# A change to a kernel

A Trainium2 kernel in raw Bass. Each change is traced through the code before it is run; then its result is given, and at the end why.

## The inputs

From the reference program:

~~~python
kernel_name = 'mk_adaln_ffn_d2_seqx_r4_59dd1c'
~~~

The reference program's inputs, by name, type and shape:

~~~text
x: float32 [8, 256, 512]
itok_Bx257_0_4111: int32 [8, 257]
itok_B_37_3939: int32 [8]
itok_B_0_6: int32 [8]
L0_cond_Wq: float32 [512, 512]
L0_cond_Wk: float32 [256, 512]
L0_cond_Wv: float32 [256, 512]
L0_cond_Wo: float32 [512, 512]
L0_cond_q_norm_scale: float32 [64]
L0_cond_k_norm_scale: float32 [64]
L0_cond_k_blocks: float32 [4112, 4, 16, 64]
L0_cond_v_blocks: float32 [4112, 4, 16, 64]
L0_ffn_gate_w: float32 [8, 512]
L0_ffn_W: float32 [512, 512]
L0_ffn_atoms: float32 [64, 4096]
L0_ffn_expert_atom_weights: float32 [8, 64]
L0_ffn_importance: float32 [8, 4096]
L0_ffn_mask_idx: int32 [4096]
L1_cond_W: float32 [512, 512]
L1_cond_A: float32 [8, 16, 512]
L1_cond_Bm: float32 [8, 512, 16]
L1_cond_scalings: float32 [8]
L1_ffn_gate_w: float32 [512, 8]
L1_ffn_fc1_w: float32 [8, 512, 512]
L1_ffn_fc1_b: float32 [8, 512]
L1_ffn_fc2_w: float32 [8, 512, 512]
L1_ffn_fc2_b: float32 [8, 512]
L1_ffn_alpha: float32 [8]
~~~

## The kernel

This version passes the check below. Parts that the changes do not touch are left out, as marked.

~~~python
import numpy as np
import concourse.bass as bass
from concourse import mybir
from contextlib import ExitStack
F32 = mybir.dt.float32
BF16 = mybir.dt.bfloat16
I32 = mybir.dt.int32
ALU = mybir.AluOpType
ACT = mybir.ActivationFunctionType
AX = mybir.AxisListType.X
P = 128
NB, T, D = 8, 256, 512
N = NB * T
NT = N // P
KC = D // P
NH, NG, HD = 8, 4, 64
# ... lines 17 to 28 left out
NE = 8
# ... lines 30 to 36 left out
CELLS = D * D
MW = 3
DX = D + 4
# ... lines 40 to 44 left out
def words(region, off, dims, dt=F32, parts=P):
    n = int(np.prod(dims))
    a = region[0:parts, off:off + n]
    if dt != F32:
        a = a.bitcast(dt)
    if len(dims) == 1:
        return a
    names = "abcd"[:len(dims)]
    return a.rearrange(f"p ({' '.join(names)}) -> p {' '.join(names)}",
                       **{c: int(d) for c, d in zip(names[1:], dims[1:])})
def program(nc, d):
    ctx = ExitStack()
    with ctx:
# ... lines 58 to 63 left out
        R1 = sb("R1", [P, 16384])
        R2 = sb("R2", [P, 16384])
        R3 = sb("R3", [P, NT * DX])
        R4 = sb("R4", [P, NT * DX])
        zero = words(R1, 0, [2048])
        wq = words(R1, 2048, [KC, D])
        tabq_a = words(R1, 4096, [NT, HD])
# ... lines 71 to 78 stand in the diff
        hits = words(R3, 2112, [NC, 3, NB * SW])
        jrow_i = words(R3, 6500, [NJ], I32)
        win = words(R3, 7012, [NB, SB])
        eqk = words(R3, 7276, [NB, 9])
# ... lines 83 to 90 left out
        wkv = words(R2, 0, [KC, D])
        mark_w = words(R2, 5632, [2])
        tabk_a = words(R2, 5888, [NT, HD])
        tabk_b = words(R2, 6912, [NT, HD])
        imp = words(R2, 7936, [ST, NE])
        wgt = words(R2, 15872, [ST, NE + 1])
# ... lines 97 to 103 stand in the diff
        nrm = [words(R2, 14336 + KD * s, [KD]) for s in range(2)]
        sq = [words(R2, 14848 + KD * s, [KD]) for s in range(2)]
        sin_t = words(R2, 15360, [NT, HD // 2])
        cos_t = words(R2, 15872, [NT, HD // 2])
        k_t = [words(R2, 1024 * s, [2, NJ]) for s in range(2)]
        q_in = words(R2, 2048, [2, D])
        q_t = [words(R2, 3072 + 1024 * s, [4, T]) for s in range(2)]
        msk_s = [words(R2, 12800 + KW * s, [KW]) for s in range(4)]
        prob = [words(R2, 5888 + KW * s, [KW]) for s in range(4)]
        prob_t = [words(R2, base, [4, NJ // P - 1, P]) for base in (7424, 14336)]
        mask = words(R2, 8960, [2, KW])
        beyond = words(R2, 9728, [NJ])
        o_t = [words(R2, base, [KC, P]) for base in (10240, 15872)]
        stage = [words(R2, 10752 + 1024 * s, [1024]) for s in range(2)]
# ... lines 118 to 120 left out
        m_w = words(R1, 0, [KC, NE, D])
        a_rows = words(R3, 0, [NT, DX])
# ... lines 123 to 128 left out
        fc1 = words(R2, 0, [KC, NE, D])
        fc2 = words(R1, 0, [KC, NE, D])
# ... lines 131 to 141 left out
        x2_rows = words(R4, 0, [NT, DX])
# ... lines 143 to 157 left out
        first = sb("first", [P, NB])
# ... lines 159 to 161 left out
        part = sb("part", [P, 4])
        iot = sb("iot", [P, 64], I32)
        iof = sb("iof", [P, 64])
# ... lines 165 to 190 left out
        root = sb("root", [P, 2, NG])
# ... lines 192 to 232 left out
        ps = ctx.enter_context(nc.psum_tensor("ps", [P, 8, 512], F32))
        rows_d = nc.dram_tensor("rows", [ROWS, DX], F32, kind="Internal").ap()
# ... lines 235 to 239 left out
            a = ps[:, b, 0:n]
            if len(dims) == 1:
                return a
            return a.rearrange("p (a b) -> p a b", b=int(dims[-1]))
# ... lines 244 to 254 stand in the diff
        S4 = {name: [sem(f"{name}_{i}") for i in range(4)] for name in ("x_in", "p1k")}
        def wait(eng, semaphore, value):
            if not isinstance(value, int) or value > 0:
                eng.wait_ge(semaphore, value)
        USES = {"open": ("p0", "p1", "q0", "k0", "k1"),
                "first": ("q1", "p0", "p1", "ct", "q0", "k0", "k1"),
                "mid": ("a0", "q1", "h0", "p0", "a1", "p1", "h1", "q0", "k0", "k1", "rt"),
                "last": ("a0", "q1", "h0", "a1", "h1", "rt", "a2"),
                "after": ("h2", "rt")}
        NO, NF, NM, NL = (len(USES[k]) for k in ("open", "first", "mid", "last"))
        def uses(B):
            kind = "open" if B < 0 else "first" if B == 0 else "mid" if B < NB - 1 else "last" if B < NB else "after"
            base = 0 if B < 0 else NO if B == 0 else NO + NF + NM * (min(B, NB - 1) - 1) + (NL if B == NB else 0)
            return {x: base + n for n, x in enumerate(USES[kind])}
# ... lines 269 to 275 left out
                end = eng.value_load(end_i[0:1, e:e + 1], min_val=0, max_val=ROWS - P * NE)
                eng.dma_start(rows_d[bass.ds(end, P), :].rearrange("p (h n) -> p h n", h=2),
                              zrow[:].unsqueeze(1).broadcast_to([P, 2, DX // 2])).then_inc(S["zrows"], 16)
# ... lines 279 to 289 stand in the diff
                    (adapt_i[:], d["adapter"].partition_broadcast(P)),
                    (scal_bc[:], d["scal"].partition_broadcast(P)),
                    (alpha_bc[:], d["alpha"].partition_broadcast(P)),
                    (ms_i[:], d["mask_idx"].rearrange("(p t) -> p t", t=ST)),
# ... lines 294 to 311 stand in the diff
            xs_end = rows_d[NE * REGION:ROWS, :].rearrange("(p a) n -> p a n", p=P)
            def zero_cells(n):
                sp.dma_start(mb[:, 2048 * n:2048 * (n + 1)], zero).then_inc(S["zdone"], 16)
            for t in range(NT):
                sp.wait_ge(S["p1o"], t + 1)
# ... lines 317 to 324 stand in the diff
                sp.dma_start(stage[m % 2], mst[:, KC - 1 - m // 4, 1024 * (m % 4):1024 * (m % 4 + 1)]).then_inc(S2["mstage"][m % 2], 16)
            sp.wait_ge(S["pre_w"], 1)
            for k in range(KC):
                for x in range(2):
# ... lines 329 to 347 stand in the diff
                if b in (1, 2):
                    e = 4 * (b - 1)
                    sp.dma_start(xs_end[:, e:e + 4, :], zero[:, 0:DX].unsqueeze(1).broadcast_to([P, 4, DX])).then_inc(S["zdone"], 16)
                for m in range(2, 6) if b == 5 else range(6, 10) if b == 6 else ():
                    sp.wait_ge(S["m_done"], m - 1)
                    fetch_m(m)
            for m in range(10, 16):
                sp.wait_ge(S["m_done"], m - 1)
                fetch_m(m)
            def expert_io(load, read, meta_read):
# ... lines 358 to 361 left out
                def following(i, slots):
                    rows = rows_of(2 * i + 2, slots)
                    sp.wait_ge(meta_read, i + 1)
                    for s in slots:
                        sp.wait_ge(read[s], i + 1)
                        fetch(rows[s], s)
                rows = rows_of(0)
                for s in range(2):
                    fetch(rows[s], s)
# ... lines 371 to 378 left out
            for _ in expert_io(S2["l_in"], S2["l_tx"], S["l_mt"]):
# ... lines 380 to 406 left out
            next(io)
            sp.dma_start(b2_bc, d["b2"].partition_broadcast(P)).then_inc(S["b2_d"], 16)
            for _ in io:
                pass
        @block.gpsimd
        def _(po):
            po.iota(iot[:, 0:32], [[1, 32]], base=0, channel_multiplier=0)
            po.iota(iot[:, 32:33], [[0, 1]], base=0, channel_multiplier=1)
            po.iota(tile_ii, [[1, NTILE]], base=0, channel_multiplier=0)
            po.iota(jrow_i, [[1, NJ]], base=-WIN, channel_multiplier=0)
# ... lines 417 to 420 left out
            po.affine_select(out=ident[:], in_=ident[:], compare_op=ALU.not_equal, fill=1.0, base=0,
                             pattern=[[-1, P]], channel_multiplier=1)
            po.drain().then_inc(S["consts"], 1)
            po.memset(zero, 0.0)
# ... lines 425 to 430 left out
            po.affine_select(out=tri[:], in_=tri[:], compare_op=ALU.is_gt, fill=0.0, base=0,
                             pattern=[[1, P]], channel_multiplier=-1)
            po.affine_select(out=band[:], in_=band[:], compare_op=ALU.is_gt, fill=1.0, base=0,
                             pattern=[[1, KW]], channel_multiplier=-1)
            po.drain()
            po.affine_select(out=band[:], in_=band[:], compare_op=ALU.is_ge, fill=1.0, base=WIN,
                             pattern=[[-1, KW]], channel_multiplier=1)
# ... lines 438 to 445 stand in the diff
            po.dma_start(raw_w1, d["w1"].rearrange(chunked, p=P)).then_inc(S["raw_dma"], 16)
            po.dma_start(raw_b, d["b_o"].rearrange(chunked, p=P)).then_inc(S["raw_dma"], 16)
            def old_rows(b):
                for c in range(2):
                    col = c * NB + b
                    po.indirect_dma_start(out=kv[b % 2][:, c, :], out_offset=None, in_=d["kv_pool"],
                                          in_offset=bass.IndirectOffsetOnAxis(ap=old_idx[:, col:col + 1], axis=0)
                                          ).then_inc(S2["kvc"][b % 2], 16)
            def new_rows(b):
                po.wait_ge(S["idx_n"], 1 if b < 2 else 2 if b < 5 else 3)
                for c in (2, 3):
                    col = c * NB + b
                    po.indirect_dma_start(out=kv[b % 2][:, c, :], out_offset=None, in_=d["new_kv"],
                                          in_offset=bass.IndirectOffsetOnAxis(ap=new_idx[:, col:col + 1], axis=0)
                                          ).then_inc(S2["kvd"][b % 2], 16)
            def scales(b):
                po.wait_ge(S["q_ss"], 2 * b + 2)
# ... lines 463 to 476 left out
                po.drain().then_inc(S["q_nw"], 1)
            def over_rows(b):
                po.wait_ge(S2["kvc"][b % 2], 32 * (b // 2 + 1))
                for c in range(2):
                    col = c * NB + b
                    po.indirect_dma_start(out=kv[b % 2][:, c, :], out_offset=None, in_=d["new_kv"],
                                          in_offset=bass.IndirectOffsetOnAxis(ap=new_idx[:, col:col + 1], axis=0),
                                          bounds_check=N - 1, oob_is_err=False).then_inc(S2["kvd"][b % 2], 16)
            def send(rows, t, c, done):
                po.indirect_dma_start(out=rows_d,
                                      out_offset=bass.IndirectOffsetOnAxis(ap=slot_i[:, c, t:t + 1], axis=0),
                                      in_=rows[:, t, :], in_offset=None).then_inc(done, 16)
            def cells(t):
                if t:
                    po.wait_ge(S["mscat"], 16 * t)
                po.indirect_dma_start(out=d["m_buf"],
# ... lines 493 to 497 left out
            for s in range(4):
                po.wait_ge(S4["p1k"][s], 16 * (NT // 4))
# ... lines 500 to 508 left out
            po.wait_ge(S["zdone"], 16 * 9)
            for b in range(1, NB):
# ... lines 511 to 514 left out
                if b + 1 < NB:
                    po.wait_ge(S["s_pv"], 4 * b)
# ... lines 517 to 523 left out
                for n in range(4):
                    if b >= 2:
                        if n == 0:
                            po.wait_ge(S["r_slot"], b - 1)
                        send(a_rows, 2 * b - 4 + n // 2, n % 2, S["xs_sc"])
# ... lines 529 to 535 left out
            po.wait_ge(S["zdone"], 16 * 11)
            for b in (NB - 2, NB - 1):
                po.wait_ge(S["r_slot"], b + 1)
                for t in (2 * b, 2 * b + 1):
                    if t == NT - 1:
                        po.wait_ge(S["e_row"], 2)
                    for c in range(2):
                        send(a_rows, t, c, S["xs_sc"])
# ... lines 544 to 557 left out
            for b in range(NB):
# ... lines 559 to 563 left out
                for t in (2 * b, 2 * b + 1):
                    for c in range(2):
                        send(x2_rows, t, c, S["x2_sc"])
# ... lines 567 to 572 left out
        def _(pe):
            def chunks(out, lhs, rhs, first=True, last=True):
                for k in range(KC):
                    m = pe.matmul(out, lhs(k), rhs(k), start=(k == 0 and first), stop=(k == KC - 1 and last))
                return m
            def turn4(out, src):
                for k in range(KC):
                    m = pe.transpose(out[:, k * P:(k + 1) * P], src[:, k * P:(k + 1) * P], ident[:])
                return m
# ... lines 582 to 599 stand in the diff
                wait(pe, bc, at[f"q{qt}"])
                turn4(ps[:, 0, :], q_in[:, qt, :]).then_inc(bk, 1)
            def turn_k(at, p, s):
                wait(pe, bc, at[f"k{p}"])
                turn_k4(ps[:, 0, :], s, p).then_inc(bk, 1)
            def dots(B, j, s):
                wait(pe, S["s_mx"], 16 * B + 2 * j - 2)
                for u in (2 * j, 2 * j + 1):
                    qt, h = u // NH, HEADS[u % NH]
                    g = h // 2
                    base, p, jj = 64 * (g % 2), g // 2, (g // 2) * 2 + h % 2
                    pe.matmul(ps[:, 2 + u % 4, 0:KW], q_t[s][base:base + 64, jj, qt * P:(qt + 1) * P],
                              k_t[s][base:base + 64, p, qt * P:qt * P + KW], start=True, stop=True).then_inc(S["s_dot"], 1)
            def turn_p(B, u):
                wait(pe, S["s_sc"], 16 * B + u + 1)
                wait(pe, S["s_pe"], 16 * B + u - 1)
                for c in range(3):
                    m = pe.transpose(ps[:, 6 + u % 2, c * P:(c + 1) * P], prob[u % 4][:, c * P:(c + 1) * P], ident[:])
                m.then_inc(S["s_pt"], 1)
            def mix(B, m, s):
                qt = m // 2
                wait(pe, S["s_pe"], 16 * B + 4 * m + 4)
                if m % 2 == 0:
                    wait(pe, S["s_ot"], 2 * B + qt)
# ... lines 624 to 628 left out
                n.then_inc(S["s_pv"], 1)
            def half(x, b):
                lo, hi = (0, D // 2) if x[0] == "a" else (D // 2, DG)
                return chunks(ps[:, b, 0:hi - lo], lambda k: o_t[int(x[1]) % 2][:, k, :], lambda k: w_o[:, k, lo:hi])
            def project(at, x, outs):
                wait(pe, S["s_ot"], outs)
                wait(pe, bc, at[x])
                half(x, 0).then_inc(bk, 1)
            def cell_sums(at):
# ... lines 638 to 642 left out
                m.then_inc(bk, 1)
            def count(at, n):
# ... lines 645 to 648 left out
                pe.matmul(ps[:, 0, 2 * NE:4 * NE], ones[:], sel, start=True, stop=True).then_inc(bk, 1)
            def period(B, s, mid, first, last):
                at = uses(B)
                for j in range(NH):
                    if j == 0:
                        wait(pe, bc, uses(B - 1)["k1"] + 1)
# ... lines 655 to 657 left out
                    if j == 0 and not first:
                        project(at, "a0", 2 * B - 1)
                    if j == 1:
                        turn_q(at, 2 * B + 1)
                    if j == 2 and not last:
                        project_q(at, 2 * B + 2)
                    if j == 4 and not last:
                        project_q(at, 2 * B + 3)
                    if j == 4 and last:
                        project(at, "h1", 2 * B)
                    if j == 6 and not last:
                        turn_q(at, 2 * B + 2)
                    if j == 7 and not last:
                        turn_k(at, 1, 1 - s)
                    if j == 7 and last:
                        count(at, B)
                    for u in (2 * j - 2, 2 * j - 1):
                        if u >= 0 or not first:
                            turn_p(B if u >= 0 else B - 1, u % 16)
                    if j == 1 and not first:
# ... lines 678 to 680 left out
                    if j == 1 and not first:
                        project(at, "h0", 2 * B - 1)
                    if j == 3 and not first:
# ... lines 684 to 686 left out
                    if j == 5 and first:
                        cell_sums(at)
                    if j == 6 and not last:
                        pe.wait_ge(S2["kvd"][1 - s], 64 * ((B + 1) // 2 + 1))
# ... lines 691 to 693 left out
                    if j == 7 and last:
                        project(at, "a2", 2 * B + 1)
            opening = uses(-1)
            pe.wait_ge(S["w_q"], 16)
            pe.wait_ge(S["kv_nr"], NT - 7)
            project_q(opening, 0)
            pe.wait_ge(S["raw_dma"], 16 * 5)
            pe.wait_ge(S["kv_nr"], NT - 6)
            for k in range(KC):
                for x in range(2):
                    col = HD * (4 * (k // 2) + 2 * x + k % 2)
                    chunks(ps[HD * x:HD * (x + 1), 1, k * NE:(k + 1) * NE], lambda o: raw_wo[:, o, col:col + HD], lambda o: gate0[:, o, :])
                chunks(ps[:, 1, 64 + k * NE:64 + (k + 1) * NE], lambda o: raw_w1[:, o, k * P:(k + 1) * P],
                       lambda o: gate1[:, o, :])
            chunks(ps[:, 1, 128:128 + NE], lambda o: raw_b[:, o, :], lambda o: gate1[:, o, :])
# ... lines 709 to 713 left out
            pe.wait_ge(S["kv_nr"], NT)
# ... lines 715 to 721 left out
            pe.wait_ge(S2["kvd"][0], 64)
# ... lines 723 to 725 left out
            pe.wait_ge(S["att_w"], 16 * (2 * KC + 1))
            periods(pe, period)
            at = uses(NB)
# ... lines 729 to 732 left out
            pe.wait_ge(S["s_ot"], 2 * NB)
# ... lines 734 to 737 left out
            pe.wait_ge(S["m_done"], 16)
# ... lines 739 to 742 left out
            def layer0(i, now, after):
                es = [pe.value_load(ex_i[0:1, bass.ds(2 * i + s, 1)], min_val=0, max_val=NE - 1) for s in now]
                for s in now:
                    pe.wait_ge(S2["l_xt"][s], i + 1)
                    wait(pe, S2["l_ye"][s], i)
                    chunks(ps[:, 2 + s, :], lambda k: xs_t[s][:, k, :], lambda k: m_w[:, k, es[s], :]
# ... lines 749 to 769 left out
            def linear(i, first, more):
                for s in range(2):
                    pe.wait_ge(S2["c_xt"][s], i + 1)
                    wait(pe, S2["c_xe"][s], i)
                    if s == 1 and not first:
                        wait(pe, S["c_rtc"], i - 1)
                    chunks(ps[:, 2 + s, 0:P], lambda k: lora_a[:, k, :], lambda k: x1_t[s][:, k, :]).then_inc(S2["c_xa"][s], 1)
                for s in range(2):
                    wait(pe, S2["c_x2"][s], i)
                    chunks(ps[:, 4 + s, 0:D // 2], lambda k: x1_t[s][:, k, :], lambda k: w1_t[:, k, 0:D // 2], last=False)
                    if s == 1 and not first:
# ... lines 781 to 783 left out
                    chunks(ps[:, 6 + s, 0:DG - D // 2], lambda k: x1_t[s][:, k, :], lambda k: w1_t[:, k, D // 2:DG], last=False)
# ... lines 785 to 801 left out
            def layer1(i, now, after):
                es = [pe.value_load(ex_i[0:1, bass.ds(2 * i + s, 1)], min_val=0, max_val=NE - 1) for s in now]
                for s in now:
# ... lines 805 to 807 left out
                    for c in range(KC):
                        m = chunks(ps[:, 2 + s, c * P:(c + 1) * P], lambda k: fc1_s[s][:, k, c * P:(c + 1) * P],
# ... lines 810 to 813 left out
                for s in now:
                    pe.wait_ge(S2["k_hg"][s], i + 1)
                    wait(pe, S2["k_yb"][s], i)
                    chunks(ps[:, 6 + s, :], lambda k: h_t[s][:, k, :], lambda k: fc2[:, k, es[s], :]
# ... lines 818 to 825 left out
        def _(ac):
            chunked = "(k p) n -> p k n"
            ac.dma_start(wkv, d["wqkv_t"].rearrange(chunked, p=P)[:, :, D:2 * D]).then_inc(S["w_kv"], 16)
# ... lines 829 to 834 left out
            ac.wait_ge(S["mark_in"], 1)
            ac.activation(mark_w[:, 0:1], mark_w[:, 0:1], ACT.Exp).then_inc(S["mark_ok"], 1)
            ac.wait_ge(S["imp_d"], 16)
# ... lines 838 to 849 stand in the diff
                c.then_inc(S["kv_sq"], 1)
            def roots(n, xs):
                ac.wait_ge(S["rec"], n + 1)
                ac.activation(root[:, xs, :].rearrange(flat), rstd[:, xs, :].rearrange(flat), ACT.Sqrt
                              ).then_inc(S["root"], 1)
            def scaled(t):
                x = t % 2
                ac.wait_ge(S["rst"], t + 1)
                wait(ac, S["p1r"], t - 1)
                for h in range(NG):
                    ac.activation(nrm[x][:, h * HD:(h + 1) * HD], ps[:, t % 8, h * HD:(h + 1) * HD], ACT.Copy, scale=rstd[:, x, h:h + 1])
                wait(ac, S4["p1k"][t % 4], 16 * (t // 4))
                ac.activation(kv_out[t % 4][:, KD:D], ps[:, t % 8, KD:D], ACT.Copy).then_inc(S["kv_nr"], 1)
# ... lines 863 to 872 left out
            bk, bc = S["bk"], S["bc"]
# ... lines 874 to 876 left out
            def out_of(use, dst):
                wait(ac, bk, use + 1)
                copy_bank(0, dst).then_inc(bc, 1)
            def squares_q(at, t):
                wait(ac, S["q_nw"], t // 2)
                wait(ac, bk, at[f"p{t % 2}"] + 1)
                for h in range(NH):
                    c = ac.activation(sq_q[t % 2][:, h * HD:(h + 1) * HD], ps[:, 0, h * HD:(h + 1) * HD], ACT.Square,
                                      accum_out=ssq[:, t % 2 * NH + h:t % 2 * NH + h + 1])
                c.then_inc(S["q_ss"], 1)
            def row_low(at, x, t):
                wait(ac, bk, at[x] + 1)
                ac.activation(a_rows[:, t, 0:D // 2], ps[:, 0, 0:D // 2], ACT.Copy).then_inc(bc, 1)
            def expo(B, u):
                wait(ac, S["s_mx"], 16 * B + u + 1)
                wait(ac, S["s_pt"], 16 * B + u - 3)
                ac.activation(prob[u % 4], msk_s[u % 4], ACT.Exp, bias=nmx[:, u:u + 1], scale=-1.0,
                              accum_out=sums[:, u:u + 1]).then_inc(S["s_exp"], 1)
            def evac(B, u):
                wait(ac, S["s_pt"], 16 * B + u + 1)
                wait(ac, S["s_pv"], 4 * B + u // 4 - 1)
                ac.activation(prob_t[u // 4 % 2][:, u % 4].rearrange(flat), ps[:, 6 + u % 2, 0:KW], ACT.Copy).then_inc(S["s_pe"], 1)
            def q_out(at, qt, s):
                out_of(at[f"q{qt}"], q_t[s][:, :, qt * P:(qt + 1) * P])
            def k_out(at, p, s):
                out_of(at[f"k{p}"], k_t[s][:, p, :])
            def o_out(B, qt, read):
                wait(ac, bk, read)
                wait(ac, S["s_pv"], 4 * B + 2 * qt + 2)
                copy_bank(1, o_t[qt].rearrange(flat)).then_inc(S["s_ot"], 1)
# ... lines 907 to 933 stand in the diff
            opening = uses(-1)
            squares_q(opening, 0)
            ac.wait_ge(S["pre_w"], 1)
# ... lines 937 to 940 left out
            squares_q(opening, 1)
            q_out(opening, 0, 0)
            for p in range(2):
                k_out(opening, p, 0)
# ... lines 945 to 947 left out
            o_out(NB - 1, 1, uses(NB - 1)["h1"] + 1)
            ac.wait_ge(S["e_lg"], 1)
            ac.activation(a_rows[:, NT - 1, D // 2:D], ps[:, 2, 0:D // 2], ACT.Copy).then_inc(S["e_row"], 1)
            ac.wait_ge(S["e_in"], 2)
            ac.activation(a_rows[:, NT - 1, 0:D // 2], ps[:, 3, 0:D // 2], ACT.Copy).then_inc(S["e_row"], 1)
            zero_ends(ac, 1, range(NE // 2, NE))
            ac.wait_ge(S["xs_sc"], 32 * NT)
            ac.wait_ge(S["m_done"], 16)
# ... lines 956 to 985 left out
            def x2_out(i, s):
                ac.wait_ge(S2["c_h"][s], i + 1)
                ac.activation(x2_rows[:, 2 * i + s, 0:D // 2], ps[:, 4 + s, 0:D // 2], ACT.Copy)
                ac.wait_ge(S2["c_g"][s], i + 1)
                ac.activation(x2_rows[:, 2 * i + s, D // 2:D], ps[:, 6 + s, 0:D // 2], ACT.Copy)
# ... lines 991 to 1043 left out
        def _(ve):
            TT, TS, CP = ve.tensor_tensor, ve.tensor_scalar, ve.tensor_copy
# ... lines 1046 to 1075 left out
            TS(ang2, ang2, float(np.float32(np.pi / 2)), None, ALU.add).then_inc(S["rope_in"], 1)
            TS(mark_w[:, 0:1], part[:, 0:1], 1.25, -1.25 * (P - 1) / 2, ALU.mult, ALU.add).then_inc(S["mark_in"], 1)
# ... lines 1078 to 1119 left out
            def index_work():
# ... lines 1121 to 1139 left out
                TT(eqk, iof[:, 0:9].unsqueeze(1).broadcast_to([P, NB, 9]), carry[:].unsqueeze(2).broadcast_to([P, NB, 9]), ALU.is_equal)
# ... lines 1141 to 1147 left out
                TT(wr_tok, iof[:, 0:SW].unsqueeze(1).broadcast_to([P, NB, SW]), first[:].unsqueeze(2).broadcast_to([P, NB, SW]), ALU.add)
                ve.drain()
                TS(wr_tok, wr_tok, float(NBLK), None, ALU.is_lt)
# ... lines 1151 to 1155 left out
                TS(junk[:, 0:1], part[:, 0:1], 1.0, None, ALU.mult)
                TS(wr_tok, iof[:, 0:SW].unsqueeze(1).broadcast_to([P, NB, SW]), float(BLK), float(BLK), ALU.mult, ALU.add)
                ve.drain()
                TT(wr_tok, wr_tok, lo[:].unsqueeze(2).broadcast_to([P, NB, SW]), ALU.subtract)
                TS(ntf[0][:], iof[:, 0:NB], float(T), None, ALU.mult)
# ... lines 1161 to 1166 left out
                TS(fidx[:, 0:2], blk[:, 0:2], float(BLK), None, ALU.mult)
# ... lines 1168 to 1173 left out
                for b0, b1 in ((0, 2), (2, 5), (5, 8)):
# ... lines 1175 to 1195 left out
                    TS(bv, bv, -float(BLK), None, ALU.add)
# ... lines 1197 to 1200 left out
                    TS(fidx[:, 0:2, bs], found[:, 0:2, bs], -float(4 * N), float(4 * N), ALU.mult, ALU.add)
# ... lines 1202 to 1208 left out
            def sums_k(n, first, xs):
                ve.wait_ge(S["kv_sq"], first + xs[-1] + 1)
# ... lines 1211 to 1213 left out
                ve.reciprocal(rstd[:, sl], ss[:, sl]).then_inc(S["rec"], 1)
                ve.wait_ge(S["root"], n + 1)
                TT(rstd[:, sl], root[:, sl], root[:, sl], ALU.mult)
                ve.drain()
                TT(rstd[:, sl], rstd[:, sl], ss[:, sl], ALU.mult)
                ve.drain().then_inc(S["ssd"], len(xs))
                TS(rstd[:, sl], rstd[:, sl], -0.5, 1.5, ALU.mult, ALU.add)
                ve.drain()
                TT(rstd[:, sl], rstd[:, sl], root[:, sl], ALU.mult)
                ve.drain().then_inc(S["rst"], len(xs))
            def rope(src, ra, rb_, a, b, heads, t):
# ... lines 1225 to 1228 left out
                for y in range(2):
                    last = TT(bv[:, :, y], sv[:, :, 1 - y], b[:, t, y * hh:(y + 1) * hh].unsqueeze(1).broadcast_to([P, heads, hh]), ALU.mult)
                return last
            def rope_k(t):
                x = t % 2
                ve.wait_ge(S["kv_nr"], t + 1)
                rope(nrm[x], rk_a, rk_b, tabk_a, tabk_b, NG, t).then_inc(S["p1r"], 1)
                ve.drain()
                wait(ve, S4["p1k"][t % 4], 16 * (t // 4))
                TT(kv_out[t % 4][:, 0:KD], rk_a, rk_b, ALU.add).then_inc(S["p1o"], 1)
                ve.drain()
            def rope_q(t):
                ve.wait_ge(S["q_ss"], t + 1)
                rope(ps[:, 0, :], rq_a, rq_b, tabq_a, tabq_b, NH, t).then_inc(S["bc"], 1)
                ve.drain()
                if t > 1:
                    ve.wait_ge(S["bk"], uses(t // 2 - 1 - (1 - t % 2))[f"q{t % 2}"] + 1)
                TT(q_in[:, t % 2, :], rq_a, rq_b, ALU.add).then_inc(S["q_rp"], 1)
                ve.drain()
            def sparse_eq(first, last):
                if first == 0:
                    ve.wait_ge(S["mask_d"], 16)
                for c in range(first, last):
                    t = slice(4 * c, 4 * c + 4)
                    TT(eq_all[:, t], mask_bc.rearrange("p (s t) -> p t s", t=ST)[:, t], ms_f[:, t].unsqueeze(2).broadcast_to([P, 4, P]),
                       ALU.is_equal).then_inc(S["eqa"], 1)
            index = index_work()
# ... lines 1256 to 1264 stand in the diff
                else:
                    sums_k(n + 1, NT - 2, (0,))
                for x in range(2):
                    rope_k(2 * n + x)
# ... lines 1269 to 1276 stand in the diff
                TS(mark_w[:, 1:2], mark_w[:, 0:1], 1.8, None, ALU.mult)
                ve.wait_ge(S["delta"], 1)
                for x in range(2):
# ... lines 1280 to 1282 left out
            def move_cells():
                ve.wait_ge(S["bk"], uses(0)["ct"] + 1)
                sums_v = ps[:, 0, 0:ST * (NE + 1)].rearrange("p (t e) -> p t e", e=NE + 1)
                CP(tot[:], sums_v[:, :, 0:NE])
                TS(dup[:], sums_v[:, :, NE], mark_w[:, 1:2], None, ALU.is_ge).then_inc(S["bc"], 1)
                CP(cell_f[:], cell_i[:])
                ve.drain()
                TS(ms_f[:], cell_f[:], -1.0, float(CELLS), ALU.mult, ALU.add)
                ve.drain()
                TS(ms_f[:], ms_f[:], part[:, 0:1], None, ALU.add)
                ve.drain()
                TT(ms_f[:], ms_f[:], dup[:], ALU.mult)
                ve.drain()
                TT(cell_f[:], cell_f[:], ms_f[:], ALU.add)
                ve.drain()
                CP(cell_i[:], cell_f[:])
                ve.drain().then_inc(S["cell_ok"], 1)
            bk, bc = S["bk"], S["bc"]
# ... lines 1301 to 1305 left out
            def build_mask(qt):
                ve.scalar_tensor_tensor(mask[:, qt, :], beyond[:, qt * P:qt * P + KW], -BIG, band[:], ALU.mult, ALU.min)
                ve.drain()
            def tops(B, j):
                if j == 0:
                    ve.wait_ge(S["q_nw"], B + 1)
                    ve.memset(junk_a[:, 0:1], 0.0)
                wait(ve, S["s_dot"], 16 * B + 2 * j + 2)
                ve.memset(junk[:, j:j + 1], 0.0)
                if 16 * B + 2 * j - 2 > 0:
                    wait(ve, S["s_exp"], 16 * B + 2 * j - 2)
                    ve.memset(junk[:, 8 + j:9 + j], 0.0)
                for u in (2 * j, 2 * j + 1):
                    ve.tensor_tensor_reduce(out=msk_s[u % 4], in0=ps[:, 2 + u % 4, 0:KW], in1=mask[:, u // NH, :],
                                            scale=q_scale[:, B % 2, u:u + 1], scalar=3e38, op0=ALU.add, op1=ALU.min,
                                            accum_out=nmx[:, u:u + 1]).then_inc(S["s_mx"], 1)
            def scale(B, j):
                v = 2 * j
                wait(ve, S["s_exp"], 16 * B + v + 2)
                ve.reciprocal(rsum[:, v % NH:v % NH + 2], sums[:, v:v + 2])
                ve.drain()
                for u in (v, v + 1):
                    TS(prob[u % 4], prob[u % 4], rsum[:, u % NH:u % NH + 1], None, ALU.mult).then_inc(S["s_sc"], 1)
            def row_high(at, x, t, half):
                wait(ve, bk, at[x] + 1)
                CP(a_rows[:, t, D // 2:D], ps[:, 0, 0:D // 2])
                TS(lg[:, half, :], ps[:, 0, D // 2:DG - D // 2], 50.0, -50.0, ALU.min, ALU.max).then_inc(bc, 1)
            def add_cells():
                for m in range(16):
                    k, r = KC - 1 - m // 4, P * (m % 4)
                    for q in range(2):
                        if q == 0:
# ... lines 1338 to 1340 left out
                            ve.wait_ge(S2["mstage"][m % 2], 16 * (m // 2 + 1))
# ... lines 1342 to 1344 left out
                        if q == 1:
                            add.then_inc(S["m_done"], 1)
# ... lines 1347 to 1383 left out
            def place(rows, t, layer, pre, tot_b, done):
# ... lines 1385 to 1405 left out
                CP(rows[:, bass.ds(t, 2), D + 3], rr[:, 0, :])
                if layer == 0:
                    CP(rows[:, bass.ds(t, 2), D + 1], diff[:])
                else:
                    TT(rows[:, bass.ds(t, 2), D + 1:D + 3].rearrange("p t c -> p c t"), best2[:], al[:], ALU.mult)
                ve.drain().then_inc(S["r_slot"], 1)
                yield
            def place0(at, t):
                wait(ve, bk, at["rt"] + 1)
                ve.memset(junk[:, 3:4], 0.0)
                return place(a_rows, t, 0, ps[:, 0, 0:2 * NE], ps[:, 0, 2 * NE:4 * NE], (bc, 1))
# ... lines 1417 to 1420 left out
            def tiles():
# ... lines 1422 to 1426 left out
                step(TS(ntf[0][:], ntf[0][:], float(P - 1), None, ALU.add))
# ... lines 1428 to 1436 left out
                TS(ntf[3][:], ntf[2][:], -float(P), float(REGION), ALU.mult, ALU.add)
# ... lines 1438 to 1442 left out
                TS(ex_r[:, 0:NTILE], ex_f[:], -1.0, float(NE), ALU.mult, ALU.add)
                step(TT(ex_c[:], ex_c[:], ntf[3][:].unsqueeze(1).broadcast_to([P, NTILE, NE]), ALU.mult))
                step(red(ex_f[:], ex_c[:], ALU.add))
                step(ve.scalar_tensor_tensor(ex_f[:], tile_io[:], float(P), ex_f[:], ALU.mult, ALU.add))
# ... lines 1447 to 1450 left out
            def period(B, s, mid, first, last):
                at = uses(B)
                for j in range(NH):
                    if j or not first:
                        scale(B if j else B - 1, (j - 1) % NH)
                    if j == 2 and not first:
                        row_high(at, "h0", 2 * B - 2, 0)
                    if j == 5 and last:
# ... lines 1459 to 1482 stand in the diff
                        chosen = choose(0)
                        next(chosen)
                    if j == (6 if last else 7) and not first:
                        next(chosen)
                    if j == 7 and not first:
                        for _ in place0(at, 2 * B - 2):
                            pass
                    if j == 7 and last:
                        wait(ve, bk, at["a2"] + 1)
                        CP(a_rows[:, 2 * B, 0:D // 2], ps[:, 0, 0:D // 2]).then_inc(bc, 1)
                    if B == 5 and j >= 3 or B > 5:
                        next(adds, None)
            def mark(rows):
                TS(rows[:, :, D], iof[:, 0:NT], float(P), 1.0, ALU.mult, ALU.add)
                ve.drain()
                TS(rows[:, :, D], rows[:, :, D], part[:, 0:1], None, ALU.add)
                ve.memset(rows[:, :, D + 2], 0.0)
                ve.drain()
            ve.wait_ge(S["consts"], 2)
            TS(region0[:], iof[:, 0:NE], float(REGION), None, ALU.mult)
            TS(band[:], band[:], -BIG, None, ALU.mult)
            ve.drain()
            CP(run[:], region0[:])
            for s in range(4):
# ... lines 1507 to 1515 stand in the diff
            scale(NB - 1, NH - 1)
            row_high(at, "h2", NT - 2, 0)
            ve.wait_ge(S["e_in"], 1)
            TS(lg[:, 1, :], ps[:, 2, D // 2:DG - D // 2], 50.0, -50.0, ALU.min, ALU.max).then_inc(S["e_lg"], 1)
            for _ in choose(0):
                pass
            for _ in place0(at, NT - 2):
# ... lines 1523 to 1525 left out
            for _ in adds:
# ... lines 1527 to 1533 left out
            def tokens(i, test):
                TS(tok_f[:], meta[:, :, 0], 0.0, float(4 * N), ALU.is_equal, ALU.mult)
# ... lines 1536 to 1538 left out
            def layer0(i, slots, after):
# ... lines 1540 to 1552 left out
                for s in slots:
                    wait(ve, S2["l_st"][s], 16 * i)
                    CP(tok_i[:, s:s + 1], tok_f[:, s:s + 1])
                    ve.wait_ge(S2["l_mm"][s], i + 1)
                    TS(y_sb[s], ps[:, 2 + s, :], w_row[:, s:s + 1], None, ALU.mult).then_inc(S2["l_ye"][s], 1)
                ve.drain()
            take_meta(0, S2["l_in"], BOTH, S["l_mt"])
            mark(x2_rows)
            with ve.Fori(0, PAIRS - 2) as i:
                layer0(i, BOTH, BOTH)
            layer0(PAIRS - 2, BOTH, LAST)
            layer0(PAIRS - 1, LAST, ())
            for s in range(2):
                ve.wait_ge(S2["l_st"][s], 16 * ((NTILE + 1 - s) // 2))
            def make_x1(i, s):
# ... lines 1568 to 1575 left out
            def place1(i):
# ... lines 1577 to 1580 left out
                return place(x2_rows, 2 * i, 1, ps[:, 3, P:P + 2 * NE], ps[:, 3, P + 2 * NE:P + 4 * NE], (S["c_rtc"], 1))
            def routed(i):
# ... lines 1583 to 1585 left out
                for _ in choose(1):
                    pass
            def linear(i, first, more):
# ... lines 1589 to 1594 left out
                if not first:
                    routed(i - 1)
                    for _ in place1(i - 1):
# ... lines 1598 to 1605 left out
            for _ in place1(NT // 2 - 1):
# ... lines 1607 to 1647 left out
def kernel(**inputs):
# ... lines 1649 to 1654 left out
    wq = a["L0_cond_Wq"].reshape(2, 2, 2, HD, D).transpose(0, 2, 1, 3, 4).reshape(NH * HD, D)
    ins = {
        "x": x,
        "x_t": x.T,
        "wqkv_t": np.concatenate([wq, a["L0_cond_Wk"], a["L0_cond_Wv"]], 0).T,
# ... lines 1660 to 1676 left out
        "mask_idx": a["L0_ffn_mask_idx"],
# ... lines 1678 to 1702 left out
~~~

## The check

Each version is built for the chip and then run in the instruction-level simulator with its race detector on. The run must end, and the outputs must be finite and agree with the reference within bounds. A version can fail by a data race, a semaphore race, a deadlock, NaN or inf, wrong values, a read of memory that it has not written, or a refusal by the build. The simulator fills memory that was never written with NaN and refuses most reads of bytes that still belong to an earlier tile.

## Change 1, to the kernel above

~~~diff
--- before.py
+++ after.py
@@ -71,8 +71,8 @@
         tabq_b = words(R1, 5120, [NT, HD])
         rq_a = words(R1, 6144, [D])
         rq_b = words(R1, 6656, [D])
-        sq_q = [words(R1, 7168 + D // 2 * s, [D // 2], BF16) for s in range(2)]
-        xq = [words(R1, 7680, [KC, P]), words(R2, 5120, [KC, P])]
+        sq_q = [words(R2, 5120 + D // 2 * s, [D // 2], BF16) for s in range(2)]
+        xq = words(R1, 7168, [KC, 2 * P])
         eq_all = words(R1, 8192, [ST, P])
         mask_bc = words(R1, 12288, [NS], I32)
         table_bc = words(R3, 0, [BLK + NB * NBLK + 24], I32)
@@ -97,7 +97,7 @@
         eaw = words(R2, 8480, [P], F32, NE)
         ang = words(R2, 8960, [NT, HD // 2])
         ang2 = words(R2, 9472, [NT, HD // 2])
-        xt = [words(R2, 10752 + 512 * s, [KC, P]) for s in range(4)]
+        xt = [words(region, base, [KC, 4 * P]) for region, base in ((R2, 10752), (R1, 8192), (R1, 10240))]
         kv_out = [words(R2, base, [D]) for base in (12800, 13312, 4096, 4608)]
         rk_a = words(R2, 13824, [KD])
         rk_b = words(R2, 14080, [KD])
@@ -244,11 +244,11 @@
         S = {}
         for name in ("rope_d gain_d p0_dma table_d imp_d mask_d atoms_d w_kv w_q raw_dma consts zero_ok rope_in rope_r idx_ok idx_n eaw_in imp_s eaw_ok mark_in mark_ok "
                      "delta wgt_ok eqa cell_ok pre_w pre_c b1_p zdone r_end zrows mscat bk bc e_in e_lg e_row "
-                     "s_dot s_mx s_exp s_sc s_pt s_pe s_pv s_ot m_done att_w kv_mm kv_sq kv_nr rec rst root ssd p1r p1o q_ss q_nw q_rp "
+                     "s_dot s_mx s_exp s_sc s_pt s_pe s_pv s_ot m_done att_w kv_mm kv_sq kv_nr rec rst root ssd p1r p1o q_ss q_nw q_rp xq "
                      "r_sel r_slot r_ok l_f l_ex l_mt k_mt r_l r_lexp acc_z xs_sc x2_sc w5 w1_ok b1_d b2_d fc1_d fc2_d c_rt c_rtc").split():
             S[name] = sem(name)
         S2 = {}
-        for name in ("mstage kvd kvc xq "
+        for name in ("mstage kvd kvc "
                      "l_in l_tx l_xt l_mm l_ye l_st k_in k_tx k_xt k_w k_m1 k_hg k_m2 k_ye k_yb k_st "
                      "c_in c_x1 c_tx c_xt c_xa c_xe c_h c_x2 c_g c_st").split():
             S2[name] = sem2(name)
@@ -279,11 +279,11 @@
         @block.sync
         def _(sp):
             xt_v = d["x_t"].rearrange("(k p) (t m) -> p k t m", p=P, m=P)
-            def load_x(t, s):
-                sp.dma_start(xt[s], xt_v[:, :, t, :]).then_inc(S4["x_in"][s], 16)
+            def load_x(g):
+                sp.dma_start(xt[g % 3], xt_v[:, :, 4 * g:4 * g + 4, :]).then_inc(S4["x_in"][g], 16)
             sp.dma_start(lens_i[:], d["lens"].partition_broadcast(P)).then_inc(S["rope_d"], 16)
             sp.dma_start(inv_f[:], d["inv_freq"].partition_broadcast(P)).then_inc(S["rope_d"], 16)
-            load_x(0, 0)
+            load_x(0)
             sp.dma_start(gains[:, 0, :], d["q_gain"].partition_broadcast(P)).then_inc(S["gain_d"], 16)
             sp.dma_start(gains[:, 1, :], d["k_gain"].partition_broadcast(P)).then_inc(S["gain_d"], 16)
             for dst, src in (
@@ -294,18 +294,20 @@
                     (eaw[:, 0:64], d["eaw"])):
                 sp.dma_start(dst, src).then_inc(S["p0_dma"], 16)
             sp.dma_start(imp, d["imp_t"].rearrange("(p t) e -> p t e", t=ST)).then_inc(S["imp_d"], 16)
-            for t in range(1, 4):
-                load_x(t, t)
+            for g in (1, 2):
+                load_x(g)
             sp.dma_start(table_bc[:, BLK:BLK + NB * NBLK], d["table"].partition_broadcast(P)).then_inc(S["table_d"], 16)
-            sp.wait_ge(S["w_kv"], 16)
             chunked = "(k p) n -> p k n"
+            def load_q(b):
+                sp.dma_start(xq, xt_v[:, :, 2 * b:2 * b + 2, :]).then_inc(S["xq"], 16)
+            sp.wait_ge(S4["x_in"][2], 16)
             sp.dma_start(wq, d["wqkv_t"].rearrange(chunked, p=P)[:, :, 0:D]).then_inc(S["w_q"], 16)
-            def load_q(t):
-                sp.dma_start(xq[t % 2], xt_v[:, :, t, :]).then_inc(S2["xq"][t % 2], 16)
-            for t in range(2):
-                load_q(t)
+            sp.wait_ge(S["kv_mm"], 4)
+            load_x(3)
             for x in range(2):
                 sp.dma_start(atoms[64 * x:64 * x + 64, :], d["atoms"][:, NS // 2 * x:NS // 2 * (x + 1)]).then_inc(S["atoms_d"], 16)
+            load_q(0)
+            sp.dma_start(mask_bc, d["mask_idx"].partition_broadcast(P)).then_inc(S["mask_d"], 16)
             np_v = d["new_kv"].rearrange("(t p) n -> p t n", p=P)
             sp.wait_ge(S["zero_ok"], 1)
             mb = d["m_buf"][0:CELLS, :].rearrange("(p a) e -> p (a e)", p=P)
@@ -317,8 +319,6 @@
                 sp.dma_start(np_v[:, t, :], kv_out[t % 4]).then_inc(S4["p1k"][t % 4], 16)
                 if t in (2, 5, 8, 11):
                     zero_cells(t // 3)
-                if t == 6:
-                    sp.dma_start(mask_bc, d["mask_idx"].partition_broadcast(P)).then_inc(S["mask_d"], 16)
             a0, x0, a1 = (d[n].rearrange("(c p a) n -> c p (a n)", c=NB, p=P) for n in ("acc0", "x", "acc1"))
             mst = d["m_buf"][0:CELLS, :].rearrange("(k p r) e -> p k (r e)", k=KC, p=P)
             def fetch_m(m):
@@ -329,19 +329,19 @@
                     row = HD * (4 * (k // 2) + 2 * x + k % 2)
                     sp.dma_start(w_o[HD * x:HD * (x + 1), k, 0:D], d["wo_t"][row:row + HD, :]).then_inc(S["att_w"], 16)
             sp.dma_start(w0_t, d["w0_t"].rearrange(chunked, p=P)).then_inc(S["att_w"], 16)
+            sp.wait_ge(S["bk"], uses(-1)["p1"] + 1)
+            load_q(1)
+            for n in range(4, 8):
+                zero_cells(n)
+            sp.dma_start(d["m_buf"][CELLS:CELLS + P, :], zero[:, 0:NE]).then_inc(S["zdone"], 16)
             for b in range(NB):
-                if b + 1 < NB:
-                    sp.wait_ge(S["bk"], uses(b - 1)["p1"] + 1)
-                    for t in range(2):
-                        load_q(2 * b + 2 + t)
+                if b + 2 < NB:
+                    sp.wait_ge(S["bk"], uses(b)["p1"] + 1)
+                    load_q(b + 2)
                 if b == 5:
                     sp.wait_ge(S["mscat"], 16 * ST)
                     for m in range(2):
                         fetch_m(m)
-                if b == 0:
-                    for n in range(4, 8):
-                        zero_cells(n)
-                    sp.dma_start(d["m_buf"][CELLS:CELLS + P, :], zero[:, 0:NE]).then_inc(S["zdone"], 16)
                 sp.wait_ge(S["s_pv"], 4 * b + 2)
                 sp.dma_start(a0[b], x0[b]).then_inc(S["acc_z"], 16)
                 sp.dma_start(a1[b], zero[:, 0:T // P * D]).then_inc(S["acc_z"], 16)
@@ -438,8 +438,8 @@
             po.drain().then_inc(S["consts"], 1)
             chunked = "(k p) n -> p k n"
             po.wait_ge(S["w_kv"], 16)
-            for s in range(4):
-                po.wait_ge(S4["x_in"][s], 16)
+            for g in range(3):
+                po.wait_ge(S4["x_in"][g], 16)
             po.dma_start(gate0[:], d["gate0_t"].rearrange(chunked, p=P)).then_inc(S["raw_dma"], 16)
             po.dma_start(gate1[:], d["gate1"].rearrange(chunked, p=P)).then_inc(S["raw_dma"], 16)
             po.dma_start(raw_wo, d["wo"].rearrange(chunked, p=P)).then_inc(S["raw_dma"], 16)
@@ -582,18 +582,19 @@
             pe.wait_ge(S["consts"], 1)
             pe.wait_ge(S["w_kv"], 16)
             for t in range(NT):
-                pe.wait_ge(S4["x_in"][t % 4], 16 * (t // 4) + 16)
+                if t % 4 == 0:
+                    pe.wait_ge(S4["x_in"][t // 4], 16)
                 wait(pe, S["kv_nr"], t - 7)
-                chunks(ps[:, t % 8, :], lambda k: xt[t % 4][:, k, :], lambda k: wkv[:, k, :]).then_inc(S["kv_mm"], 1)
+                chunks(ps[:, t % 8, :], lambda k: xt[t // 4 % 3][:, k, t % 4 * P:(t % 4 + 1) * P], lambda k: wkv[:, k, :]).then_inc(S["kv_mm"], 1)
             bk, bc = S["bk"], S["bc"]
             def turn_k4(out, s, p):
                 for c in range(NC):
                     m = pe.transpose(out[:, c * P:(c + 1) * P], kv[s][:, c, p * P:(p + 1) * P], ident[:])
                 return m
             def project_q(at, t):
-                pe.wait_ge(S2["xq"][t % 2], 16 * (t // 2) + 16)
+                pe.wait_ge(S["xq"], 16 * (t // 2) + 16)
                 wait(pe, bc, at[f"p{t % 2}"])
-                chunks(ps[:, 0, :], lambda k: xq[t % 2][:, k, :], lambda k: wq[:, k, :]).then_inc(bk, 1)
+                chunks(ps[:, 0, :], lambda k: xq[:, k, t % 2 * P:(t % 2 + 1) * P], lambda k: wq[:, k, :]).then_inc(bk, 1)
             def turn_q(at, t):
                 qt = t % 2
                 pe.wait_ge(S["q_rp"], t + 1)
@@ -838,12 +839,9 @@
             ac.activation(imp.rearrange("p a b -> p (a b)"), imp.rearrange("p a b -> p (a b)"), ACT.Sigmoid
                           ).then_inc(S["imp_s"], 1)
             flat = "p a b -> p (a b)"
-            xt_v = d["x_t"].rearrange("(k p) (t m) -> p k t m", p=P, m=P)
             def squares(t):
                 x = t % 2
                 ac.wait_ge(S["kv_mm"], t + 1)
-                if t + 4 < NT:
-                    ac.dma_start(xt[t % 4], xt_v[:, :, t + 4, :]).then_inc(S4["x_in"][t % 4], 16)
                 wait(ac, S["ssd"], t - 1)
                 for h in range(NG):
                     c = ac.activation(sq[x][:, h * HD:(h + 1) * HD], ps[:, t % 8, h * HD:(h + 1) * HD], ACT.Square, accum_out=ss[:, x, h:h + 1])
@@ -907,27 +905,28 @@
             def period(B, s, mid, first, last):
                 at = uses(B)
                 for j in range(NH):
-                    if j == 1 and not first:
-                        row_low(at, "a0", 2 * B - 2)
                     if j == 1:
                         q_out(at, 1, s)
                     if j == 2 and not first:
                         o_out(B - 1, 1, uses(B - 1)["h1"] + 1 if B > 1 else 0)
-                    if j == 3 and not last:
-                        squares_q(at, 2 * B + 2)
                     if j == 4 and not first:
                         row_low(at, "a1", 2 * B - 1)
-                    if j == 5 and not last:
-                        squares_q(at, 2 * B + 3)
                     if j == 6:
                         o_out(B, 0, at["h0"] + 1 if not first else 0)
                     if j == 6 and not last:
                         q_out(at, 0, 1 - s)
                     if j == 7 and not last:
-                        k_out(at, 0, 1 - s)
                         k_out(at, 1, 1 - s)
                     for u in (2 * j, 2 * j + 1):
                         expo(B, u)
+                    if j == 0 and not first:
+                        row_low(at, "a0", 2 * B - 2)
+                    if j == 2 and not last:
+                        squares_q(at, 2 * B + 2)
+                    if j == 4 and not last:
+                        squares_q(at, 2 * B + 3)
+                    if j == 6 and not last:
+                        k_out(at, 0, 1 - s)
                     for u in (2 * j - 2, 2 * j - 1):
                         if u >= 0 or not first:
                             evac(B if u >= 0 else B - 1, u % 16)
@@ -1256,9 +1255,9 @@
             next(index)
             sums_k(0, 0, BOTH)
             for n in range(NT // 2 - 1):
-                if n < 3:
+                if n < 6:
                     next(index)
-                if n == 3:
+                if n == 6:
                     tables(0, tabq_a, tabq_b)
                 if n + 1 < NT // 2 - 1:
                     sums_k(n + 1, 2 * n + 2, BOTH)
@@ -1269,8 +1268,7 @@
             sums_k(NT // 2, NT - 2, (1,))
             for x in range(2):
                 rope_k(NT - 2 + x)
-            for _ in range(4):
-                next(index)
+            next(index)
             def cell_weights():
                 ve.wait_ge(S["mark_ok"], 1)
                 CP(wgt[:, :, NE], mark_w[:, 0:1].broadcast_to([P, ST]))
@@ -1459,24 +1457,22 @@
                         row_high(at, "h1", 2 * B - 1, 1)
                     if j == 6 and mid:
                         row_high(at, "h1", 2 * B - 1, 1)
+                    if j == 6 and first:
+                        move_cells()
                     tops(B, j)
                     if j == 0:
                         build_mask(1)
                     if j == 2 and not last:
                         outside(B + 1)
-                    if j in (1, 2) and first:
-                        sparse_eq(4 * j - 4, 4 * j)
+                    if j == 4 and not last:
+                        build_mask(0)
                     if j == 3 and not last:
                         rope_q(2 * B + 2)
                     if j == 5 and not last:
                         rope_q(2 * B + 3)
-                    if j == 5 and not last:
-                        build_mask(0)
-                    if B < 2 and j in (3, 4, 5, 6):
+                    if first and j in (1, 2, 4, 7) or B in (1, 2) and j in (1, 4):
                         next(index)
-                    if j == 6 and first:
-                        move_cells()
-                    if j == 7 and B == 1:
+                    if j == 6 and B == 2:
                         mark(a_rows)
                         ve.memset(ex_r, 0.0)
                     if j == (5 if last else 6) and not first:
@@ -1507,9 +1503,10 @@
                 ve.wait_ge(S4["p1k"][s], 16 * (NT // 4))
                 ve.memset(junk[:, 6 + s:7 + s], 0.0)
             rope_q(0)
+            sparse_eq(0, 8)
+            rope_q(1)
             outside(0)
             build_mask(0)
-            rope_q(1)
             cell_weights()
             periods(ve, period)
             at = uses(NB)
~~~

### Trace

1. The diff in order.
 - Layout: `sq_q` moves from R1 7168 to R2 5120. `xq` becomes one buffer, R1 7168..8192. `xt` becomes three 2048-word slots, at R2 10752, R1 8192 and R1 10240.
 - Semaphores: `xq` becomes a single semaphore; `x_in[g]` now serves one group of four tiles.
 - SP: grouped `load_x`, `load_q` per batch pair, `mask_bc` loaded earlier, zero cells moved ahead of the loop.
 - Pool: waits on three `x_in` instead of four.
 - PE: new `xt` and `xq` indices.
 - ACT: the x loads go; the period's copies are reordered around `expo`.
 - DVE: `next(index)` calls respread, `sparse_eq` moved before the periods, `move_cells` moved before `tops`, `build_mask(0)` moved to j 4, `mark(a_rows)` moved from B 1 j 7 to B 2 j 6.

2. Space. `xq` holds 4*256 = 1024 words, 7168..8192, and ends at `eq_all`. `sq_q` takes 256 words twice, 5120..5632, ending at `mark_w`; `kv_out` and `q_t` end at 5120. `xt[0]` covers 10752..12800, up to `kv_out[0]`, as the four old slots did. `xt[1]` and `xt[2]` fill 8192..12288, the bytes of `eq_all` up to `mask_bc`. Other names on left-out lines cannot be checked.

3. Does `eq_all` overwrite x tiles still in use? `sparse_eq(0, 8)` follows every `rope_k`, whose `ve.wait_ge(S["kv_nr"], t + 1)` reaches 16. ACT raises that only after `kv_mm` for the tile. The matmuls have read `xt` by then.

4. `load_x` by hand. Groups 0, 1, 2 go to slots 0, 1, 2; group 3 reuses slot 0 after `sp.wait_ge(S["kv_mm"], 4)`, which covers tiles 0..3. PE tile 13 waits `x_in[3]` from tile 12 and reads slot 0, columns 128..256. Each `x_in` semaphore carries one DMA to 16, so counts of two DMAs never mix. The source is `[P,4,4,P]` against `[P,4,512]`: element counts and order agree, though the Trainium skill does not say whether the builder asks for equal ranks.

5. `load_q`. Load 0 gives 16; load 1 waits on `uses(-1)["p1"] + 1`; load b+2 waits on `uses(b)["p1"] + 1`. PE tile t wants `16 * (t // 2) + 16`: tile 3 wants 32, tile 15 wants 128, and there are 8 loads. Before each load both projections from the old contents have completed, so both overwrite and count are ordered.

6. Removed waits. SP loses `w_kv` before the `wq` load; `wq` is only written there, and PE still waits on `w_q`. The `zdone` total is 4 + 4 + 1 = 9 before the loop, matching `16 * 9`.

7. Could the reordering in period 0 deadlock? DVE at j 6 blocks in `move_cells` on `ct`. PE issues `cell_sums` at j 5, after `turn_p` 8 and 9, which need `s_sc` 10 from the DVE `scale` at j 5, and after `p1` is freed by `rope_q(3)` at DVE j 5. Both come before. ACT's `squares_q(2B+2)` follows `expo` at j 2 and PE projects it at j 2; `rope_q` reads it at j 3. No cycle shows on printed lines.

8. The index generator. Old steps: 1 + 3 + 4 = 8 before the periods, then 4 in B 0 and 4 in B 1, total 16. New: 1 + 6 + 1 = 8, then 4 in B 0, 2 in B 1 (j 1, 4), 2 in B 2 (j 1, 4), total 16. `ms_f` for `sparse_eq` had to exist by 8 steps before, and 8 have run now too. The generator finishes in B 2, which explains moving `mark` to B 2 j 6: its scratch (`hits`, `win`, `eqk`) shares R3 with `a_rows`.

9. Who reads what `mark` writes? It sets column D to the token number and column D+2 to 0 for every tile: `TS(rows[:, :, D], ...)`, `ve.memset(rows[:, :, D + 2], 0.0)`. `send` reads `rows[:, t, :]`, the whole row with both columns. Is every send after the mark?
 - DVE period 1, j 7: `place0(at, 0)` runs since `not first`, ending in `ve.drain().then_inc(S["r_slot"], 1)`. So `r_slot` is 1 at the end of period 1.
 - Pool at b = 2: `po.wait_ge(S["s_pv"], 4 * b)` asks for 8, the end of batch 1's mixes; then `po.wait_ge(S["r_slot"], b - 1)` asks for 1; then `send(a_rows, 0, 0, ...)`, tiles 0 and 1, two copies each.
 - Before the change `mark` stood in period 1 j 7 just ahead of `place0`, so `r_slot` 1 implied the mark. Now it stands in period 2 j 6, after that increment. The next `r_slot`, 2, comes at period 2 j 7, and Pool wants 2 only at b = 3.

10. Does another wait close it? `s_pv` 8 is met with batch 1's last mix, whose probabilities PE finishes transposing at period 2 j 0, since `turn_p(B - 1, ...)` takes u 14 and 15 there. If the left-out lines call `scales(3)` first, that waits for `q_ss` 8, given by `squares_q(7)` on ACT after `expo` at j 4, still not after the DVE's j 6. In the other direction, `mark` waits on nothing of `xs_sc`. Lines 511-523 are partly left out, but no printed semaphore is raised by DVE between the mark and `r_slot` 2 for Pool to use.

11. Consequence: the scatter DMAs of tiles 0 and 1 read columns D and D+2 while DVE may write them, with no order. A send that gets ahead carries leftover bytes in place of the token number, so values would also be wrong. Here no printed semaphore wait orders these DMAs' reads against the Vector engine's writes in `mark`; the Trainium skill's architecture page calls unsynchronised concurrent access to the same memory a real hazard.

12. Remaining places. `build_mask(0)` at j 4 follows `tops(B, 4)`, where `u // NH` is 1 for u 8 and 9; `mask[:, 0]` was last read at j 3. `outside(B + 1)` precedes it at j 2. `tables(0, ...)` at n 6 is still before `rope_q(0)`. These hold on printed lines.

13. Weighing: the unordered pair of step 9 exists on every schedule, since `r_slot` 1 no longer covers `mark`. A race detector should meet it before the outputs are compared. Left-out Pool waits are the remaining doubt. Forecast: a data race on `a_rows`, with wrong token columns behind it.

Verdict before the run: it fails with a data race (chance of passing: 7 in 100).

### Result

The version failed with a data race.

~~~text
RaceCondition: Single-core race (core 0)
WRITE(R3) without proper synchronization with prior op READ(R3) that updates xs_sc to 32, but this WRITE only waited on xs_sc >= 0. The prior op is SDMA packets on SWDGE queue 0 (qPoolDynamic) engines 0,1,2,3,4,5,6,7,8,9,10,11,12,13,14,15 (#41 on engine 0).
Prior Instruction I-838 :  PL DMACopy out=[dt.float32@rows_set:[[516, 18432], [1, 516]]] in=[dt.float32@R3_set:[[8256, 128], [1, 516]], dt.int32@slot_i_set+16:[[32, 128], [1, 1]], R[Pool_last_index_836]] queue=qPoolDynamic mode=Copy oob_is_err=True cce_op=AluOpType.bypass single_packet=False ant_dge_precooked=False  update:S[xs_sc]+=16
Current Instruction I-7416 : DVE TensorScalarPtr out=[dt.float32@R3_set+512:[[8256, 128], [516, 16]]] in=[dt.float32@iof_set:[[64, 128], [1, 16]], 128, 1] op0=AluOpType.mult reverse0=False op1=AluOpType.add reverse1=False apply_transpose=False is_tensor_scalar_addr=False is_scalar_tensor_tensor=False is_tensor_tensor_scan=False negate_second_output=False 
~~~

## Trying a fix

Steps 9 to 11 found this fault. The current DVE write, `R3+512` with 16 elements 516 apart, is `mark`'s column D; the prior read, at `slot_i_set+16`, is tile 0's second `send`, taking `xs_sc` to 32. `mark` must precede period 1's `place0`, with all sixteen index steps before it.

~~~diff
--- before.py
+++ after.py
@@ -1471,7 +1471,7 @@
                     if j == 5 and not last:
                         rope_q(2 * B + 3)
-                    if first and j in (1, 2, 4, 7) or B in (1, 2) and j in (1, 4):
+                    if first and j in (1, 2, 4, 7) or B == 1 and j in (3, 4, 5, 6):
                         next(index)
-                    if j == 6 and B == 2:
+                    if j == 7 and B == 1:
                         mark(a_rows)
                         ve.memset(ex_r, 0.0)
~~~

The count stays 8 + 4 + 4 = 16, so the index scratch is finished when `mark` runs at period 1 j 7. `place0` then raises `r_slot` to 1 after the drained mark, and every `send` is ordered behind it. The last four index steps return to places that passed before. The risk is a later fault which this race hid, in the shared `xq`, the moved `sq_q` or ACT's new order; the printed waits cover those. Chance of passing: 82 in 100.

The patched version passed the check.

The run confirms that `mark(a_rows)` in period 1, j 7, ahead of `place0`, closes the race, and that the moved buffers pass; the patched version was not run on a chip. The patch cures the fault and gives up the spread of index steps into period 2. "must" with "all sixteen index steps" is too strong: `r_slot` 1 releases tiles 0 and 1 alone, so marking those rows alone ahead of `place0` should also serve. That was not run, and whether the last index steps leave those rows alone rests on left-out lines.

## Why change 1 failed

A semaphore increment covers only the writes placed before it. Before the change `mark(a_rows)` stood just ahead of `place0` in period 1, so Pool's wait for `r_slot` covered its columns too. The change puts it in period 2, after that increment, and Pool's wait no longer covers it. A chip would meet the fault too: the Trainium skill's architecture page calls unsynchronised concurrent access a real hazard, and in the order reported tile 0 is sent before `mark` writes its token number. The check stopped at the race, so whether the outputs come out wrong was not seen.

The trace in hindsight. The forecast of the trace was right, and step 9 decided it. Recounted and holding: 8 `load_q` calls, 9 `zdone` increments before the loop, 16 index steps, `s_pv` 8, `q_ss` 8. Steps 2, 7, 8 and 10 leaned on left-out lines: the body of `index_work` in step 8 is mostly unprinted, and step 10 put the call of `scales(3)` only as a condition. Step 1's "per batch pair" is loose: each `load_q` fetches the two tiles of one batch. The result settles the doubt in step 13: no unseen Pool wait closed the pair. The patched version takes back the later `mark` and the new places of the last four index steps and keeps the rest, so the layout, the loads and the reordered copies hide no fault that this check finds.

To carry over. When a block that writes columns of a shared row buffer is moved later, find every semaphore increment it used to precede, and check whether a DMA or another engine released by that increment reads or writes those columns with no other wait that covers the block.
